# A change to a kernel

A Trainium2 kernel in raw Bass. Each change is traced through the code before it is run; then its result is given, and at the end why.

## The inputs

From the reference program:

~~~python
kernel_name = 'mk_perceiver_d2_seqx_r8_117eb7'
~~~

The reference program's inputs, by name, type and shape:

~~~text
x: float32 [2, 128, 128]
ctx_1024: float32 [2, 2048, 128]
mask_BxS2_ik0: int32 [2, 2048]
L0_xattn_Wq: float32 [128, 128]
L0_xattn_bq: float32 [128]
L0_xattn_Wk: float32 [128, 128]
L0_xattn_bk: float32 [128]
L0_xattn_Wv: float32 [128, 128]
L0_xattn_bv: float32 [128]
L0_xattn_Wo: float32 [128, 128]
L0_xattn_bo: float32 [128]
L0_attn_Wq: float32 [128, 128]
L0_attn_Wk: float32 [128, 128]
L0_attn_Wv: float32 [128, 128]
L0_attn_Wo: float32 [128, 128]
L0_ffn_Wr: float32 [128, 8]
L0_ffn_br: float32 [8]
L0_ffn_W1: float32 [8, 128, 512]
L0_ffn_b1: float32 [8, 512]
L0_ffn_W2: float32 [8, 512, 128]
L0_ffn_b2: float32 [8, 128]
L1_xattn_Wq: float32 [128, 128]
L1_xattn_Wkv: float32 [128, 256]
L1_xattn_Wproj: float32 [128, 128]
L1_xattn_bproj: float32 [128]
L1_attn_W_in: float32 [128, 512]
L1_attn_b_in: float32 [512]
L1_attn_conv_w: float32 [256, 1, 4]
L1_attn_conv_b: float32 [256]
L1_attn_W_bc: float32 [256, 512]
L1_attn_b_bc: float32 [512]
L1_attn_log_decay: float32 [256]
L1_attn_W_out: float32 [256, 128]
L1_attn_b_out: float32 [128]
L1_ffn_w_gate: float32 [512, 128]
L1_ffn_w_up: float32 [512, 128]
L1_ffn_w_down: float32 [128, 512]
~~~

## The kernel

This version passes the check below. Parts that the changes do not touch are left out, as marked.

~~~python
import concourse.bass as bass
from concourse import mybir
from contextlib import ExitStack
import numpy as np
ALU = mybir.AluOpType
ACT = mybir.ActivationFunctionType
AX = mybir.AxisListType
F32 = mybir.dt.float32
BF16 = mybir.dt.bfloat16
I32 = mybir.dt.int32
U32 = mybir.dt.uint32
P = 128
B = 2
H, DH = 16, 8
G = 4
J = H // G
CTX = 2048
NT = CTX // P
NS = 2
E, SLOTS, CAP = 8, 32, 20
HC = 4
EPS = 1e-5
SCALE = DH ** -0.5
NEG = -1e30
ZEROED = 13
MAGIC = 1.5 * 2 ** 23
def columns(**widths):
    at, out = 0, {}
    for name, w in widths.items():
        out[name] = (at, at + w)
        at += w
    return out, at
FIRST, FIRST_W = columns(wq=P, wk=P, wv=P, bq=1, bk=1, ctx=B * P)
CONST, CONST_W = columns(ident=P, causal=P, before=P, cos=P, sin=P, delta=J, slot=SLOTS, tile=1, batch=B, expert=E, group=G)
CONSTB, CONSTB_W = columns(ident=P, causal=P, before=P)
SELF, SELF_W = columns(wq=P, wqs=P, wk=P, wks=P, wv=P, wo=G * P)
ROWS, ROWS_W = columns(bv=P, bo=P, br=E, bproj=P, bout=P)
MOE, MOE_W = columns(wr=E, b1=E * HC, b2=2 * P)
CROSS, CROSS_W = columns(wq=P, wk=P, wv=P, wo=G * P)
SCAN, SCAN_W = columns(win=4 * P, bin=4, cw=8, cb=2, bbc=4, ld=2, wout=2 * P, wbc=8 * P)
FFN, FFN_W = columns(gate=4 * P, up=4 * P, down=4 * P)
def program(nc, d):
    with ExitStack() as ctx:
        def sb(name, shape, dt=F32):
            return ctx.enter_context(nc.sbuf_tensor(name, shape, dt))
        def ps(name, shape, dt=F32):
            return ctx.enter_context(nc.psum_tensor(name, shape, dt))
        made = {}
        def sem(name):
            if name not in made:
                made[name] = ctx.enter_context(nc.semaphore(name))
            return made[name]
        X = sb("X", [P, B, P])
        first = sb("first", [P, FIRST_W])
# ... lines 55 to 65 left out
        mask = sb("mask", [B * NT, P], I32)
        def part(t, table, name):
            a, b = table[name]
            return t[:, a:b]
        def tile(t, b):
            return t[:, b * P:(b + 1) * P]
        ident = part(const, CONST, "ident")
        identb = part(constb, CONSTB, "ident")
        delta = part(const, CONST, "delta")
        group = part(const, CONST, "group")
        ones = sb("ones", [P, P])
# ... lines 77 to 84 left out
        xnT = sb("xnT", [P, B * P])
        QZ = sb("QZ", [P, B, G, P])
        KT = sb("KT", [P, P])
        QT = sb("QT", [P, P])
        rope = sb("rope", [P, 2, 2, P])
        KB = sb("KB", [P, B, J, P])
        KBx = sb("KBx", [P, B * NS, J, P])
        VA = sb("VA", [P, B, H, 32])
        VB = sb("VB", [P, B, H, 32])
        VX = sb("VX", [P, B * NS, H, 32])
        MX = sb("MX", [P, B * G, J])
        PR = sb("PR", [P, 4, NS * J, P])
        PT = sb("PT", [P, 4, NS * J, P])
        OQ = sb("OQ", [P, G * P])
        OD = sb("OD", [P, H, 32])
        rden = sb("rden", [P, H])
        ON = sb("ON", [P, B, G, P])
        keepm = sb("keepm", [B * NT, P])
        act32 = sb("act32", [B * NT, 1])
        actv = sb("actv", [B * NT, 1])
        actb = sb("actb", [B * NT, B])
# ... lines 106 to 109 left out
        ids = sb("ids", [1, B, NT], I32)
# ... lines 111 to 117 left out
        ctxS = sb("ctxS", [P, B * NS, P])
        maskS = sb("maskS", [1, B * NS, P], I32)
# ... lines 120 to 185 left out
        S = ps("S", [P, 4, 512])
        T = ps("T", [P, 2, 512])
        O = ps("O", [P, 512])
        D = ps("D", [P, 512])
        block = ctx.enter_context(nc.Block())
        @block.sync
        def _(e):
            e.dma_start(X[:, :, :], d["x"].rearrange("b t c -> t b c")).then_inc(sem("x_in"), 16)
            e.dma_start(first[:, :], d["first"]).then_inc(sem("first_in"), 16)
            e.dma_start(mask[:, :], d["mask"].rearrange("b (j k) -> (b j) k", k=P)).then_inc(sem("mask_in"), 16)
            e.dma_start(rows[:, :], d["rows"]).then_inc(sem("rows_in"), 16)
            e.dma_start(woA[:, :, :], d["woA"]).then_inc(sem("woA_in"), 16)
            e.dma_start(selfw[:, :], d["selfw"]).then_inc(sem("self_in"), 16)
            e.dma_start(cross[:, :], d["cross"]).then_inc(sem("cross_in"), 16)
            e.wait_ge(sem("list_made"), 1)
            for b in range(B):
                for s in range(NS):
                    t = e.value_load(ids[0:1, b, s:s + 1], min_val=0, max_val=NT - 1)
                    e.dma_start(ctxS[:, b * NS + s, :],
                                d["ctxT"][:, b, bass.ds(t * P, P)]).then_inc(sem("ctxS_in"), 16)
                    e.dma_start(maskS[:, b * NS + s, :],
                                d["mask"][b:b + 1, bass.ds(t * P, P)]).then_inc(sem("maskS_in"), 16)
            e.dma_start(moe[:, :], d["moe"]).then_inc(sem("moe_in"), 16)
            for i in range(4):
                e.dma_start(w1[:, 2 * i:2 * i + 2, :], d["w1"][:, 2 * i:2 * i + 2, :]).then_inc(sem(f"w1_in{i}"), 16)
            for i in range(2):
                e.dma_start(w2[:, 16 * i:16 * i + 16, :],
                            d["w2"][:, 16 * i:16 * i + 16, :]).then_inc(sem(f"w2_in{i}"), 16)
            e.dma_start(scanw[:, :], d["scanw"]).then_inc(sem("scan_in"), 16)
            e.dma_start(ffn[:, :], d["ffn"]).then_inc(sem("ffn_in"), 16)
            with e.If(e.value_load(most[0:1, 0:1], min_val=0, max_val=NT) > NS):
                for b in range(B):
                    n = e.value_load(cnti[0:1, b:b + 1], min_val=0, max_val=NT)
# ... lines 219 to 222 left out
                            e.dma_start(gctx[:, :], d["ctxT"][:, b, bass.ds(t * P, P)]).then_inc(sem(f"gctx_in{b}"), 16)
                            e.dma_start(gmask[:, :], d["mask"][b:b + 1, bass.ds(t * P, P)]).then_inc(sem(f"gmask_in{b}"), 16)
# ... lines 225 to 229 left out
        def _(e):
            e.memset(neghalf[:, :], -0.5).then_inc(sem("pool_const"), 1)
            e.memset(ones[:, :], 1.0).then_inc(sem("pool_const"), 1)
            e.memset(twos[:, :], 2.0).then_inc(sem("pool_const"), 1)
            e.memset(onesb[:, :], 1.0).then_inc(sem("pool_const"), 1)
# ... lines 235 to 240 left out
            def power(n):
                for b in range(B):
                    e.wait_ge(sem("veps"), B * n + b + 1)
                    e.tensor_tensor(rstd[:, b:b + 1], veps[:, b:b + 1], neghalf[:, 0:1], ALU.pow).then_inc(sem("rstd"), 1)
# ... lines 245 to 247 left out
            power(2)
            e.wait_ge(sem("scan_in"), 16)
            e.tensor_scalar(bgh[:, :], part(scanw, SCAN, "bin")[:, 2:4], 0.5, None, ALU.mult).then_inc(sem("bgh"), 1)
            e.wait_ge(sem("avec"), 1)
            e.wait_ge(sem("pool_zero"), 5)
            for ct in range(2):
                for b in range(B):
                    e.tensor_copy(decay[:, ct, b, 1:P],
                                  avec[:, 2 + ct:3 + ct].to_broadcast([P, P - 1])).then_inc(sem("decay"), 1)
            power(3)
            e.wait_ge(sem("wscale"), 1)
            for m in range(3):
                w = ffn[:, m * HC * P:(m + 1) * HC * P]
                if m:
                    e.wait_ge(sem("w_round"), 3 * m)
                e.tensor_scalar(wtmp[:, :], w, wscale[:, m:m + 1], MAGIC, ALU.mult, ALU.add).then_inc(sem("w_round"), 1)
                e.wait_ge(sem("w_round"), 3 * m + 1)
                e.tensor_scalar(wtmp[:, :], wtmp[:, :], MAGIC, 1.0, ALU.subtract, ALU.min).then_inc(sem("w_round"), 1)
# ... lines 266 to 270 left out
        def _(e):
            e.dma_start(const[:, :], d["const"]).then_inc(sem("const_in"), 16)
            e.wait_ge(sem("const_in"), 16)
            e.activation(constb[:, :], const[:, 0:CONSTB_W], ACT.Copy).then_inc(sem("constb"), 1)
            def softmax(p, ns):
                def exps(i):
                    e.wait_ge(sem(p + "shifted"), i + 1)
                    t = PR[:, i % 4, 0:ns * J, :]
                    e.activation(t, t, ACT.Exp).then_inc(sem(p + "exp"), 1)
                def evac(i):
                    for s in range(ns):
                        u = i * ns + s
                        e.wait_ge(sem(p + "transposed"), u + 1)
                        if i >= 4:
                            e.wait_ge(sem(p + "pv"), i - 3)
                        e.activation(PT[:, i % 4, s * J:(s + 1) * J, :], T[:, u % 2, :].rearrange("p (j k) -> p j k", j=J),
                                     ACT.Copy).then_inc(sem(p + "pt"), 1)
                exps(0)
                for i in range(1, B * G):
                    exps(i)
                    evac(i - 1)
                evac(B * G - 1)
            def xn_transposed(n, b):
                e.wait_ge(sem("xn_t"), B * n + b + 1)
                e.activation(tile(xnT, b), T[:, b, 0:P], ACT.Copy).then_inc(sem("xnT"), 1)
# ... lines 296 to 299 left out
                             ACT.Copy).then_inc(sem("A_va"), 1)
            for b in range(B):
                xn_transposed(0, b)
            softmax("A_", 1)
            for b in range(B):
                xn_transposed(1, b)
                e.wait_ge(sem("B_v"), b + 1)
                e.activation(VB[:, b, :, 0:DH], T[:, b, P:2 * P].rearrange("p (h d) -> p h d", d=DH),
                             ACT.Copy).then_inc(sem("B_va"), 1)
            softmax("B_", 1)
            for b in range(B):
                xn_transposed(2, b)
            e.wait_ge(sem("C_lg"), 1)
            e.activation(lg[:, :, :], lg[:, :, :], ACT.Exp).then_inc(sem("C_exp"), 1)
            e.wait_ge(sem("D_v"), 1)
            for s in range(B * NS):
                e.activation(VX[:, s, :, 0:DH], D[:, s * P:(s + 1) * P].rearrange("p (h d) -> p h d", d=DH),
                             ACT.Copy).then_inc(sem("D_va"), 1)
            e.wait_ge(sem("scan_in"), 16)
            e.activation(avec[:, 0:2], part(scanw, SCAN, "ld"), ACT.Exp).then_inc(sem("decay_exp"), 1)
            for b in range(B):
                e.wait_ge(sem("C_buf"), b + 1)
# ... lines 322 to 324 left out
            e.activation(combT[:, :, :, :].rearrange("p b h t -> p (b h t)"), D[:, :], ACT.Copy).then_inc(sem("C_cts"), 1)
            e.wait_ge(sem("ffn_in"), 16)
            for m in range(3):
                if m:
# ... lines 329 to 334 left out
                e.activation(t, t, ACT.Relu).then_inc(sem("C_h"), 1)
            for b in range(B):
                xn_transposed(3, b)
            softmax("D_", NS)
            with e.If(e.value_load(most[0:1, 0:1], min_val=0, max_val=NT) > NS):
                for b in range(B):
                    n = e.value_load(cnti[0:1, b:b + 1], min_val=0, max_val=NT)
# ... lines 342 to 349 left out
            for ct in range(2):
                e.wait_ge(sem("E_u"), ct + 1)
                e.activation(upad[:, ct, :, 3:P + 3], S[:, ct, 0:B * P].rearrange("p (b t) -> p b t", b=B),
                             ACT.Identity, bias=part(scanw, SCAN, "bin")[:, ct:ct + 1]).then_inc(sem("E_up"), 1)
            e.wait_ge(sem("bgh"), 1)
            for ct in range(2):
                e.wait_ge(sem("E_g"), ct + 1)
                e.activation(thg[:, ct, :], S[:, 2 + ct, 0:B * P], ACT.Tanh, scale=0.5,
                             bias=bgh[:, ct:ct + 1]).then_inc(sem("E_thg"), 1)
            for ct in range(2):
                e.wait_ge(sem("E_conv"), ct + 1)
                e.activation(th[:, ct, :], conv[:, ct, :, :].rearrange("p b t -> p (b t)"), ACT.Tanh,
                             scale=0.5).then_inc(sem("E_th"), 1)
            for ct in range(2):
                e.wait_ge(sem("E_c"), ct + 1)
                e.activation(cT[:, ct, :], (O, D)[ct][:, 0:B * P], ACT.Identity, scale=0.5,
                             bias=part(scanw, SCAN, "bbc")[:, 2 + ct:3 + ct]).then_inc(sem("E_cs"), 1)
            for b in range(B):
                e.wait_ge(sem("F_gate"), 2 * b + 1)
                e.wait_ge(sem("F_ch"), 1)
                e.activation(thf[:, b, :], S[:, 2 * b, :], ACT.Tanh, scale=ch[:, b:b + 1]).then_inc(sem("F_th"), 1)
            for b in range(B):
                e.wait_ge(sem("F_hqt"), b + 1)
# ... lines 373 to 375 left out
        def _(e):
            count = [0]
            def link(ins):
                count[0] += 1
                ins.then_inc(sem("dve_step"), 1)
                e.wait_ge(sem("dve_step"), count[0])
            def residual(p, b, half=False):
                e.wait_ge(sem(p + "out"), b + 1)
                if half:
                    link(e.scalar_tensor_tensor(X[:, b, :], S[:, b, 0:P], 0.5, X[:, b, :], ALU.mult, ALU.add))
                else:
                    link(e.tensor_tensor(X[:, b, :], X[:, b, :], S[:, b, 0:P], ALU.add))
            def moments(b):
                link(e.bn_stats(stats[:, b, :], X[:, b, :]))
                link(e.bn_aggr(mv[:, b, :], stats[:, b, :]))
                e.tensor_scalar(veps[:, b:b + 1], mv[:, b, 1:2], EPS, None, ALU.add).then_inc(sem("veps"), 1)
            def normalise(n, b):
                e.wait_ge(sem("rstd"), B * n + b + 1)
                e.tensor_scalar(xn[:, b, :], X[:, b, :], mv[:, b, 0:1], rstd[:, b:b + 1], ALU.subtract,
                                ALU.mult).then_inc(sem("xn"), 1)
            def softmax(p, ns, scale_by=None, between=(), early=None):
                def shift(i):
                    g = i % G
                    k = g if ns == 1 else 2 * (g % 2)
                    sc = S[:, k:k + ns, :].rearrange("p s (j k) -> p s j k", j=J)
                    e.wait_ge(sem(p + "scores"), i + 1)
                    if ns == 1:
                        link(e.tensor_reduce(MX[:, i, :], sc[:, 0], AX.X, ALU.max))
                    else:
                        link(e.tensor_reduce(MX[:, i, :], sc.rearrange("p s j k -> p j s k"), AX.XY, ALU.max))
                    if i >= 4:
                        e.wait_ge(sem(p + "transposed"), (i - 3) * ns)
                    m = MX[:, i, :].unsqueeze(1).unsqueeze(3).to_broadcast([P, ns, J, P])
                    e.tensor_tensor(PR[:, i % 4, 0:ns * J, :].rearrange("p (s j) k -> p s j k", s=ns), sc, m,
                                    ALU.subtract).then_inc(sem(p + "shifted"), 1)
                def divide(b, bank, g0, g1, n):
                    w = (g1 - g0) * P
                    e.wait_ge(sem(p + "pv"), n)
                    q = OQ[:, 0:w].rearrange("p (c d) -> p c d", d=32)
                    h = (g1 - g0) * J
                    link(e.transpose(OQ[:, 0:w], bank[:, 0:w]))
                    link(e.reciprocal(rden[:, 0:h], q[:, :, DH]))
                    r = rden[:, 0:h].unsqueeze(2).to_broadcast([P, h, DH])
                    if scale_by is None:
                        link(e.tensor_tensor(OD[:, 0:h, 0:DH], q[:, :, 0:DH], r, ALU.mult))
                    else:
                        link(e.scalar_tensor_tensor(OD[:, 0:h, 0:DH], q[:, :, 0:DH], scale_by[:, b:b + 1], r, ALU.mult,
                                                    ALU.mult))
                    e.transpose(ON[:, b, g0:g1, :].rearrange("p g q -> p (g q)"),
                                OD[:, 0:h, :].rearrange("p h d -> p (h d)")).then_inc(sem(p + "on"), 1)
                for i in range(B * G):
                    shift(i)
                    if i == 1:
                        for work in between:
                            work()
                    if i == G + 1:
                        divide(0, O, 0, G, G)
                divide(1, D, 0, G - 1, 2 * G - 1)
                if early:
                    early()
                divide(1, O, G - 1, G, 2 * G)
            def first_batch(p, half=False):
                residual(p, 0, half)
                moments(0)
            def second_batch(p, n, half=False, meanwhile=None):
                normalise(n, 0)
                residual(p, 1, half)
                moments(1)
                if meanwhile:
                    meanwhile()
                normalise(n, 1)
            e.wait_ge(sem("x_in"), 16)
            def k_of_A():
                e.wait_ge(sem("const_in"), 16)
                e.wait_ge(sem("A_k"), 1)
                for b in range(B):
                    e.scalar_tensor_tensor(KB[:, b, :, :], S[:, 0, b * P:(b + 1) * P].unsqueeze(1).to_broadcast([P, J, P]),
                                           part(first, FIRST, "bk"), delta.unsqueeze(2).to_broadcast([P, J, P]),
                                           ALU.add, ALU.mult).then_inc(sem("A_kb"), 1)
            for b in range(B):
                moments(b)
            for b in range(B):
                normalise(0, b)
            k_of_A()
            def tile_list():
                e.wait_ge(sem("mask_in"), 16)
                link(e.tensor_scalar(keepm[:, :], mask[:, :], 0.0, None, ALU.not_equal))
                link(e.tensor_reduce(act32[:, :], keepm[:, :], AX.X, ALU.max))
                e.tensor_scalar(actv[:, :], part(const, CONST, "tile")[0:B * NT], act32[:, 0:1], None, ALU.mult).then_inc(sem("act"), 1)
                e.tensor_scalar(actb[:, :], part(const, CONST, "batch")[0:B * NT], act32[:, 0:1], None, ALU.mult).then_inc(sem("act"), 1)
                e.wait_ge(sem("act_t"), 1)
                e.tensor_copy(lstin[:, :, :].rearrange("p b j -> p (b j)"), D[0:1, 0:B * NT])
                e.tensor_copy(cnti[:, :], D[0:1, B * NT:B * NT + B])
                e.tensor_reduce(most[:, :], D[0:1, B * NT:B * NT + B], AX.X, ALU.max)
                link(e.tensor_copy(cnt[:, :], D[:, B * NT:B * NT + B]))
                for b in range(B):
                    link(e.max(lst[:, b, 0:8], lstin[:, b, :]))
                for b in range(B):
                    link(e.match_replace(lsttmp[:, b, :], lst[:, b, 0:8], lstin[:, b, :], 0.0))
                for b in range(B):
                    last = e.max(lst[:, b, 8:16], lsttmp[:, b, :])
                link(last)
                link(e.tensor_scalar(idf[:, :, :], lst[:, :, :], 1.0, 1.0, ALU.max, ALU.subtract))
                e.tensor_copy(ids[:, :, :], idf[:, :, :]).then_inc(sem("list_made"), 1)
                link(e.tensor_scalar(have[:, :, :], lst[:, :, 0:NS], 0.0, None, ALU.is_gt))
                link(e.tensor_scalar(anyk[:, :], cnt[:, :], 1.0, None, ALU.min))
                link(e.reciprocal(ranyk[:, :], anyk[:, :]))
                link(e.tensor_tensor(nanf[:, :], ranyk[:, :], anyk[:, :], ALU.mult))
            def spread(out, b, source, bias=None):
                q = source.unsqueeze(1).to_broadcast([P, G, P])
                m = group.unsqueeze(2).to_broadcast([P, G, P])
                if bias is None:
                    return e.tensor_tensor(out[:, b, :, :], q, m, ALU.mult)
                return e.scalar_tensor_tensor(out[:, b, :, :], q, bias, m, ALU.add, ALU.mult)
            for b in range(B):
                e.wait_ge(sem("A_q"), b + 1)
                spread(QZ, b, T[:, b, P:2 * P], part(first, FIRST, "bq")).then_inc(sem("A_qt"), 1)
            softmax("A_", 1, between=[tile_list], early=lambda: first_batch("A_"))
            second_batch("A_", 1)
            cs = const[:, CONST["cos"][0]:CONST["sin"][1]].rearrange("p (k t) -> p k t", k=2)
            def rotate(b):
                banks = (S[:, 0, :], S[:, 2, :]) if b == 0 else (O, D)
                for k, (bank, name, out) in enumerate(zip(banks, ("B_k", "B_q"), (KT, QT))):
                    e.wait_ge(sem(name), b + 1)
                    link(e.tensor_tensor(rope[:, k, :, :], bank[:, 0:2 * P].rearrange("p (k t) -> p k t", k=2), cs,
                                         ALU.mult))
                    link(e.tensor_tensor(out[:, :], rope[:, k, 0, :], rope[:, k, 1, :], ALU.add))
                    if k == 0:
                        e.tensor_tensor(KB[:, b, :, :], KT[:, :].unsqueeze(1).to_broadcast([P, J, P]),
                                        delta.unsqueeze(2).to_broadcast([P, J, P]), ALU.mult).then_inc(sem("B_kb"), 1)
                    else:
                        spread(QZ, b, QT[:, :]).then_inc(sem("B_qt"), 1)
            rotate(0)
            softmax("B_", 1, between=[lambda: rotate(1)], early=lambda: first_batch("B_"))
            def decay_vector():
                e.wait_ge(sem("decay_exp"), 1)
                link(e.tensor_scalar(avec[:, 0:2], avec[:, 0:2], 1.0, None, ALU.add))
                e.reciprocal(avec[:, 2:4], avec[:, 0:2]).then_inc(sem("avec"), 1)
            def keys_of_D():
# ... lines 515 to 517 left out
                        e.wait_ge(sem("maskS_in"), 16 * B * NS)
# ... lines 519 to 523 left out
                for t in range(B * NS):
                    e.tensor_tensor(KBx[:, t, :, :], O[:, t * P:(t + 1) * P].unsqueeze(1).to_broadcast([P, J, P]),
                                    delta.unsqueeze(2).to_broadcast([P, J, P]), ALU.mult).then_inc(sem("D_kb"), 1)
            second_batch("B_", 2)
            e.wait_ge(sem("C_logits"), 1)
            L = S[:, 2, 0:B * E].rearrange("p (b e) -> p b e", b=B)
# ... lines 530 to 562 left out
            for i in range(4):
                e.wait_ge(sem("C_hp"), i + 1)
                e.tensor_tensor(hid[:, 2 * i:2 * i + 2, :, :].rearrange("p e h s -> p (e h) s"),
                                S[:, i, :].rearrange("p (q s) -> p q s", q=2 * HC),
                                b1[:, 2 * HC * i:2 * HC * (i + 1)].unsqueeze(2).to_broadcast([P, 2 * HC, B * SLOTS]),
                                ALU.add).then_inc(sem("C_hb"), 1)
            e.wait_ge(sem("C_y"), 1)
            e.tensor_tensor(ysb[:, :, :, :].rearrange("p b h c -> p b (h c)"), O[:, :].rearrange("p (b n) -> p b n", b=B),
                            part(moe, MOE, "b2").unsqueeze(1).to_broadcast([P, B, 2 * P]), ALU.add).then_inc(sem("C_ys"), 1)
            first_batch("C_")
            def weight_scales():
                e.wait_ge(sem("F_wsum"), 1)
                link(e.tensor_scalar(wmean[:, :], D[:, 0:3], 1.0 / (HC * P * P), EPS, ALU.mult, ALU.max))
                e.reciprocal(wscale[:, :], wmean[:, :]).then_inc(sem("wscale"), 1)
            second_batch("C_", 3, meanwhile=weight_scales)
            for b in range(B):
                e.wait_ge(sem("D_q"), b + 1)
                spread(QZ, b, T[:, b, P:2 * P]).then_inc(sem("D_qt"), 1)
            def general(b):
                n = e.value_load(cnti[0:1, b:b + 1], min_val=0, max_val=NT)
                e.memset(gm[:, :], NEG).then_inc(sem(f"g_kvs{b}"), 1)
                e.memset(gV[:, :, DH:DH + 1], 1.0)
                e.memset(gacc[:, :, :], 0.0).then_inc(sem(f"g_acc{b}"), 1)
                e.drain()
                with e.Fori(0, NT) as i:
                    with e.If(n > i):
                        e.wait_ge(sem(f"gmask_in{b}"), i * 16 + 16)
                        e.tensor_scalar(gkeep[:, :], gmask[:, :], 0.0, None, ALU.not_equal)
                        e.drain()
                        e.tensor_scalar(gbias[0:1, :], gkeep[:, :], 1.0, -NEG, ALU.subtract, ALU.mult)
                        e.wait_ge(sem(f"g_kv{b}"), i + 1)
                        e.tensor_tensor(gKB[:, :, :], T[:, 0, 0:P].unsqueeze(1).to_broadcast([P, J, P]),
                                        delta.unsqueeze(2).to_broadcast([P, J, P]), ALU.mult)
                        e.tensor_copy(gV[:, :, 0:DH], T[:, 0, P:2 * P].rearrange("p (h d) -> p h d", d=DH))\
                            .then_inc(sem(f"g_kvs{b}"), 1)
                        e.wait_ge(sem(f"g_scores{b}"), i + 1)
                        sc = S[:, :, :].rearrange("p g (j k) -> p (g j) k", j=J)
                        e.tensor_reduce(gmt[:, :], sc, AX.X, ALU.max)
                        e.drain()
                        e.tensor_tensor(gmn[:, :], gmt[:, :], gm[:, :], ALU.max)
                        e.drain()
                        e.tensor_tensor(gal[:, :], gm[:, :], gmn[:, :], ALU.subtract)
                        e.drain()
                        e.tensor_copy(gm[:, :], gmn[:, :])
                        e.tensor_tensor(PR[:, 0:2, :, :].rearrange("p a j k -> p (a j) k"), sc,
                                        gmn[:, :].unsqueeze(2).to_broadcast([P, H, P]), ALU.subtract)\
                            .then_inc(sem(f"g_shift{b}"), 1)
                        for half in range(2):
                            e.wait_ge(sem(f"g_t{b}"), 2 * i + (half + 1))
                            e.tensor_copy(PT[:, half, :, :].rearrange("p j k -> p (j k)"),
                                          T[:, :, :].rearrange("p a n -> p (a n)")).then_inc(sem(f"g_ts{b}"), 1)
                        e.tensor_tensor(gsc[:, :, :], gacc[:, :, :], gal[:, :].unsqueeze(2).to_broadcast([P, H, DH + 1]),
                                        ALU.mult)
                        e.drain()
                        e.wait_ge(sem(f"g_pv{b}"), i + 1)
                        e.tensor_tensor(gacc[:, :, :], gsc[:, :, :],
                                        S[:, 0, 0:H * (DH + 1)].rearrange("p (h d) -> p h d", h=H), ALU.add)\
                            .then_inc(sem(f"g_acc{b}"), 1)
                        e.drain()
                e.reciprocal(grd[:, :], gacc[:, :, DH])
                e.drain()
                e.scalar_tensor_tensor(gpad[:, :, 0:DH], gacc[:, :, 0:DH], nanf[:, b:b + 1],
                                       grd[:, :].unsqueeze(2).to_broadcast([P, H, DH]), ALU.mult, ALU.mult)\
                    .then_inc(sem(f"g_pad{b}"), 1)
                e.wait_ge(sem(f"g_back{b}"), 1)
                e.tensor_copy(ON[:, b, :, :].rearrange("p g q -> p (g q)"), O[:, :]).then_inc(sem(f"g_on{b}"), 1)
# ... lines 629 to 646 left out
            for ct in range(2):
                e.wait_ge(sem("E_th"), ct + 1)
                e.scalar_tensor_tensor(su[:, ct, :], th[:, ct, :], 1.0, conv[:, ct, :, :].rearrange("p b t -> p (b t)"),
                                       ALU.add, ALU.mult).then_inc(sem("E_su"), 1)
            e.wait_ge(sem("decay"), 4)
            for ct in range(2):
# ... lines 653 to 663 left out
            e.wait_ge(sem("xn"), 12)
            def quantise(ins3, src, peak, scale, factor, tmp, out):
                link(e.tensor_scalar(peak, peak, EPS, None, ALU.max))
                link(e.reciprocal(scale, peak))
# ... lines 668 to 702 left out
        def _(e):
            def mm(out, lhsT, rhs, start=True, stop=True):
                return e.matmul(out, lhsT, rhs, start=start, stop=stop, skip_group_check=True)
            def norm_t(n, b):
                e.wait_ge(sem("xn"), B * n + b + 1)
                e.transpose(T[:, b, 0:P], xn[:, b, :], ident).then_inc(sem("xn_t"), 1)
            def softmax(p, ns, kb, v, bias, between=None, early=None):
                def scores(i):
                    b, g = divmod(i, G)
                    if g == 0:
                        e.wait_ge(sem(p + "kb"), (b + 1) * ns)
                        e.wait_ge(sem(p + "qt"), b + 1)
                    if ns == 1:
                        if i >= 4:
                            e.wait_ge(sem(p + "shifted"), i - 3)
                    elif i >= 2:
                        e.wait_ge(sem(p + "shifted"), i - 1)
                    for s in range(ns):
                        k = g if ns == 1 else 2 * (g % 2) + s
                        bias(S[:, k, :].rearrange("p (j k) -> p j k", j=J), b * ns + s)
                        last = mm(S[:, k, :], QZ[:, b, g, :], kb[:, b * ns + s, :, :].rearrange("p j k -> p (j k)"),
                                  start=False)
                    last.then_inc(sem(p + "scores"), 1)
                def turn(i):
                    e.wait_ge(sem(p + "exp"), i + 1)
                    if i == 0:
                        e.wait_ge(sem(p + "qt"), B)
                        e.wait_ge(sem(p + "va"), B * ns)
                    for s in range(ns):
                        u = i * ns + s
                        if u >= 2:
                            e.wait_ge(sem(p + "pt"), u - 1)
                        for j in range(J):
                            last = e.transpose(T[:, u % 2, j * P:(j + 1) * P], PR[:, i % 4, s * J + j, :], ident)
                        last.then_inc(sem(p + "transposed"), 1)
                def pv(i):
                    b, g = divmod(i, G)
                    e.wait_ge(sem(p + "pt"), (i + 1) * ns)
                    bank, c = (O, g) if b == 0 else (D, g)
                    if i == G and between:
                        e.wait_ge(sem("list_made"), 1)
                    if i == B * G - 1:
                        e.wait_ge(sem(p + "on"), 1)
                        bank, c = O, 0
                    for s in range(ns):
                        for j in range(J):
                            last = e.matmul(bank[32 * j:32 * j + 32, c * P:(c + 1) * P], v[:, b * ns + s, g * J + j, :],
                                            PT[:, i % 4, s * J + j, :], start=(s == 0), stop=(s == ns - 1),
                                            tile_position=(0, 32 * j), skip_group_check=True)
                    last.then_inc(sem(p + "pv"), 1)
                ahead = 4 if ns == 1 else 2
                for i in range(ahead):
                    scores(i)
                for i in range(B * G):
                    turn(i)
                    if i + ahead < B * G:
                        scores(i + ahead)
                    if i == 1 and between:
                        between()
                    if i:
                        pv(i - 1)
                if early:
                    early()
                pv(B * G - 1)
            def project(p, b, wo, brow):
                if brow is not None:
                    mm(S[:, b, 0:P], ones[0:1, :], brow, stop=False)
                for g in range(G):
                    e.wait_ge(sem(p + "on"), b + 1 if g < G - 1 or b == 0 else 3)
                    last = mm(S[:, b, 0:P], ON[:, b, g, :], wo[:, g * P:(g + 1) * P],
                              start=(g == 0 and brow is None), stop=(g == G - 1))
                last.then_inc(sem(p + "out"), 1)
            def causal(out, t):
                mm(out, identb, part(constb, CONSTB, "causal").unsqueeze(1).to_broadcast([P, J, P]), stop=False)
            def kept(out, t):
                mm(out, onesb[:, :], biasS[:, t, :].unsqueeze(1).to_broadcast([P, J, P]), stop=False)
            e.wait_ge(sem("first_in"), 16)
            fctx = part(first, FIRST, "ctx")
            mm(S[:, 0, 0:B * P], part(first, FIRST, "wk"), fctx).then_inc(sem("A_k"), 1)
            e.wait_ge(sem("pool_const"), 4)
            e.wait_ge(sem("rows_in"), 16)
            for b in range(B):
                mm(S[:, 1, b * P:(b + 1) * P], tile(fctx, b), part(first, FIRST, "wv"), stop=False)
                mm(S[:, 1, b * P:(b + 1) * P], ones[0:1, :], part(rows, ROWS, "bv"), start=False).then_inc(sem("A_v"), 1)
            e.wait_ge(sem("const_in"), 16)
            for b in range(B):
                norm_t(0, b)
            for b in range(B):
                e.wait_ge(sem("xnT"), b + 1)
                mm(T[:, b, P:2 * P], part(first, FIRST, "wq"), tile(xnT, b)).then_inc(sem("A_q"), 1)
            e.wait_ge(sem("constb"), 1)
            def active_tiles():
                e.wait_ge(sem("act"), 2)
                mm(D[0:1, 0:B * NT], actv[:, :], ident[0:B * NT, 0:B * NT])
                mm(D[:, B * NT:B * NT + B], ones[0:B * NT, :], actb[:, :]).then_inc(sem("act_t"), 1)
            def project_A(b):
                e.wait_ge(sem("woA_in"), 16)
                project("A_", b, woA[:, :, :].rearrange("p g c -> p (g c)"), part(rows, ROWS, "bo"))
            e.wait_ge(sem("A_va"), B)
            softmax("A_", 1, KB, VA, causal, between=active_tiles, early=lambda: project_A(0))
            project_A(1)
            e.wait_ge(sem("self_in"), 16)
            for b in range(B):
# ... lines 806 to 813 left out
            def project_B(b):
                project("B_", b, part(selfw, SELF, "wo"), None)
            softmax("B_", 1, KB, VB, causal, early=lambda: project_B(0))
            project_B(1)
            e.wait_ge(sem("moe_in"), 16)
            for b in range(B):
                norm_t(2, b)
# ... lines 821 to 825 left out
            e.wait_ge(sem("ctxS_in"), 16 * B * NS)
            mm(O[:, :], part(cross, CROSS, "wk"), ctxS[:, :, :].rearrange("p s k -> p (s k)")).then_inc(sem("D_k"), 1)
            for t in range(B * NS):
                last = mm(D[:, t * P:(t + 1) * P], ctxS[:, t, :], part(cross, CROSS, "wv"))
# ... lines 830 to 846 left out
            for i in range(4):
                e.wait_ge(sem(f"w1_in{i}"), 16)
                for k in range(2 * HC):
                    ex, hc = 2 * i + k // HC, k % HC
# ... lines 851 to 854 left out
            for h in range(2):
                e.wait_ge(sem("C_h"), 2 * h + 2)
                e.wait_ge(sem(f"w2_in{h}"), 16)
                for b in range(B):
                    q = 2 * b + h
# ... lines 860 to 881 left out
            def general(b):
                n = e.value_load(cnti[0:1, b:b + 1], min_val=0, max_val=NT)
                with e.Fori(0, NT) as i:
                    with e.If(n > i):
                        e.wait_ge(sem(f"gctx_in{b}"), i * 16 + 16)
                        e.wait_ge(sem(f"g_acc{b}"), i + 1)
                        mm(T[:, 0, 0:P], part(cross, CROSS, "wk"), gctx[:, :])
                        mm(T[:, 0, P:2 * P], gctx[:, :], part(cross, CROSS, "wv")).then_inc(sem(f"g_kv{b}"), 1)
                        e.wait_ge(sem(f"g_kvs{b}"), i + 2)
                        for g in range(G):
                            mm(S[:, g, :].rearrange("p (j k) -> p j k", j=J), onesb[:, :],
                               gbias[:, :].unsqueeze(1).to_broadcast([P, J, P]), stop=False)
                            last = mm(S[:, g, :], QZ[:, b, g, :],
                                      gKB[:, :, :].rearrange("p j k -> p (j k)"), start=False)
                        last.then_inc(sem(f"g_scores{b}"), 1)
                        e.wait_ge(sem(f"g_exp{b}"), i + 1)
                        for half in range(2):
                            if half:
                                e.wait_ge(sem(f"g_ts{b}"), 2 * i + 1)
                            for k in range(8):
                                last = e.transpose(T[:, k // 4, (k % 4) * P:(k % 4 + 1) * P], PR[:, half, k, :], ident)
                            last.then_inc(sem(f"g_t{b}"), 1)
                        e.wait_ge(sem(f"g_ts{b}"), 2 * i + 2)
                        for h in range(H):
                            last = mm(S[:, 0, h * (DH + 1):(h + 1) * (DH + 1)], PT[:, h // 8, h % 8, :], gV[:, h, :])
                        last.then_inc(sem(f"g_pv{b}"), 1)
                e.wait_ge(sem(f"g_pad{b}"), 1)
                for g in range(G):
                    last = e.transpose(O[:, g * P:(g + 1) * P],
                                       gpad[:, g * J:(g + 1) * J, :].rearrange("p j c -> p (j c)"), ident)
                last.then_inc(sem(f"g_back{b}"), 1)
                e.wait_ge(sem(f"g_on{b}"), 1)
# ... lines 914 to 964 left out
    def put(name, value):
        a, b = CONST[name]
        c[:, a:b] = value
# ... lines 968 to 983 left out
    def pack(table, width, parts, n=P):
        out = np.zeros((n, width), np.float32)
        for name, v in parts.items():
            a, b = table[name]
            out[:, a:b] = v
        return out
    def heads(w):
        out = np.zeros((J, 32, G, P), np.float32)
        out[:, 0:DH] = w.reshape(G, J, DH, P).transpose(1, 2, 0, 3)
        return out.reshape(P, G * P)
    def tiles(w, n):
        return w.reshape(n, P, -1).transpose(1, 0, 2).reshape(P, -1)
    def cols(v, n):
        return v.reshape(n, P).T
    ctxT = np.ascontiguousarray(i["ctx_1024"].transpose(2, 0, 1))
# ... lines 999 to 1027 left out
def kernel(**inputs):
    import concourse.bacc as bacc
    from concourse.bass_utils import run_bass_kernel_spmd
    nc = bacc.Bacc("TRN2", target_bir_lowering=False, num_devices=1)
    arrays = {f"in_{k}": v for k, v in layout({k: np.asarray(v) for k, v in inputs.items()}).items()}
    d = {k[3:]: nc.dram_tensor(k, v.shape, mybir.dt.from_np(v.dtype), kind="ExternalInput").ap()
         for k, v in arrays.items()}
    d["out"] = nc.dram_tensor("out_0", (B, P, P), F32, kind="ExternalOutput").ap()
    program(nc, d)
    r = run_bass_kernel_spmd(nc, [arrays], core_ids=[0])
    return r.results[0]["out_0"]
~~~

## The check

Each version is built for the chip and then run in the instruction-level simulator with its race detector on. The run must end, and the outputs must be finite and agree with the reference within bounds. A version can fail by a data race, a semaphore race, a deadlock, NaN or inf, wrong values, a read of memory that it has not written, or a refusal by the build. The simulator fills memory that was never written with NaN and refuses most reads of bytes that still belong to an earlier tile.

## Change 1, to the kernel above

~~~diff
--- before.py
+++ after.py
@@ -85,7 +85,8 @@
         xnT = sb("xnT", [P, B * P])
         QZ = sb("QZ", [P, B, G, P])
         KT = sb("KT", [P, P])
-        QT = sb("QT", [P, P])
+        QT = sb("QT", [P, B, P])
+        bqs = sb("bqs", [P, G])
         rope = sb("rope", [P, 2, 2, P])
         KB = sb("KB", [P, B, J, P])
         KBx = sb("KBx", [P, B * NS, J, P])
@@ -197,14 +198,6 @@
             e.dma_start(woA[:, :, :], d["woA"]).then_inc(sem("woA_in"), 16)
             e.dma_start(selfw[:, :], d["selfw"]).then_inc(sem("self_in"), 16)
             e.dma_start(cross[:, :], d["cross"]).then_inc(sem("cross_in"), 16)
-            e.wait_ge(sem("list_made"), 1)
-            for b in range(B):
-                for s in range(NS):
-                    t = e.value_load(ids[0:1, b, s:s + 1], min_val=0, max_val=NT - 1)
-                    e.dma_start(ctxS[:, b * NS + s, :],
-                                d["ctxT"][:, b, bass.ds(t * P, P)]).then_inc(sem("ctxS_in"), 16)
-                    e.dma_start(maskS[:, b * NS + s, :],
-                                d["mask"][b:b + 1, bass.ds(t * P, P)]).then_inc(sem("maskS_in"), 16)
             e.dma_start(moe[:, :], d["moe"]).then_inc(sem("moe_in"), 16)
             for i in range(4):
                 e.dma_start(w1[:, 2 * i:2 * i + 2, :], d["w1"][:, 2 * i:2 * i + 2, :]).then_inc(sem(f"w1_in{i}"), 16)
@@ -213,6 +206,14 @@
                             d["w2"][:, 16 * i:16 * i + 16, :]).then_inc(sem(f"w2_in{i}"), 16)
             e.dma_start(scanw[:, :], d["scanw"]).then_inc(sem("scan_in"), 16)
             e.dma_start(ffn[:, :], d["ffn"]).then_inc(sem("ffn_in"), 16)
+            e.wait_ge(sem("list_made"), 1)
+            for b in range(B):
+                for s in range(NS):
+                    t = e.value_load(ids[0:1, b, s:s + 1], min_val=0, max_val=NT - 1)
+                    e.dma_start(ctxS[:, b * NS + s, :],
+                                d["ctxT"][:, b, bass.ds(t * P, P)]).then_inc(sem("ctxS_in"), 16)
+                    e.dma_start(maskS[:, b * NS + s, :],
+                                d["mask"][b:b + 1, bass.ds(t * P, P)]).then_inc(sem("maskS_in"), 16)
             with e.If(e.value_load(most[0:1, 0:1], min_val=0, max_val=NT) > NS):
                 for b in range(B):
                     n = e.value_load(cnti[0:1, b:b + 1], min_val=0, max_val=NT)
@@ -272,7 +273,12 @@
             e.dma_start(const[:, :], d["const"]).then_inc(sem("const_in"), 16)
             e.wait_ge(sem("const_in"), 16)
             e.activation(constb[:, :], const[:, 0:CONSTB_W], ACT.Copy).then_inc(sem("constb"), 1)
-            def softmax(p, ns):
+            def queries(p, b, source, bias=None):
+                for g in range(G):
+                    last = e.activation(QZ[:, b, g, :], source, ACT.Identity, scale=group[:, g:g + 1],
+                                        bias=0.0 if bias is None else bias[:, g:g + 1])
+                last.then_inc(sem(p + "qt"), 1)
+            def softmax(p, ns, between=None):
                 def exps(i):
                     e.wait_ge(sem(p + "shifted"), i + 1)
                     t = PR[:, i % 4, 0:ns * J, :]
@@ -288,6 +294,8 @@
                 exps(0)
                 for i in range(1, B * G):
                     exps(i)
+                    if i == 1 and between:
+                        between()
                     evac(i - 1)
                 evac(B * G - 1)
             def xn_transposed(n, b):
@@ -300,13 +308,21 @@
                              ACT.Copy).then_inc(sem("A_va"), 1)
             for b in range(B):
                 xn_transposed(0, b)
+            e.wait_ge(sem("bqs"), 1)
+            for b in range(B):
+                e.wait_ge(sem("A_q"), b + 1)
+                queries("A_", b, T[:, b, P:2 * P], bqs)
             softmax("A_", 1)
             for b in range(B):
                 xn_transposed(1, b)
                 e.wait_ge(sem("B_v"), b + 1)
                 e.activation(VB[:, b, :, 0:DH], T[:, b, P:2 * P].rearrange("p (h d) -> p h d", d=DH),
                              ACT.Copy).then_inc(sem("B_va"), 1)
-            softmax("B_", 1)
+            def queries_B(b):
+                e.wait_ge(sem("B_qr"), b + 1)
+                queries("B_", b, QT[:, b, :])
+            queries_B(0)
+            softmax("B_", 1, between=lambda: queries_B(1))
             for b in range(B):
                 xn_transposed(2, b)
             e.wait_ge(sem("C_lg"), 1)
@@ -335,6 +351,9 @@
                 e.activation(t, t, ACT.Relu).then_inc(sem("C_h"), 1)
             for b in range(B):
                 xn_transposed(3, b)
+            for b in range(B):
+                e.wait_ge(sem("D_q"), b + 1)
+                queries("D_", b, T[:, b, P:2 * P])
             softmax("D_", NS)
             with e.If(e.value_load(most[0:1, 0:1], min_val=0, max_val=NT) > NS):
                 for b in range(B):
@@ -445,24 +464,23 @@
                     meanwhile()
                 normalise(n, 1)
             e.wait_ge(sem("x_in"), 16)
+            e.wait_ge(sem("const_in"), 16)
+            e.wait_ge(sem("first_in"), 16)
+            e.tensor_scalar(bqs[:, :], group, part(first, FIRST, "bq"), None, ALU.mult).then_inc(sem("bqs"), 1)
             def k_of_A():
                 e.wait_ge(sem("const_in"), 16)
                 e.wait_ge(sem("A_k"), 1)
                 for b in range(B):
-                    e.scalar_tensor_tensor(KB[:, b, :, :], S[:, 0, b * P:(b + 1) * P].unsqueeze(1).to_broadcast([P, J, P]),
+                    e.scalar_tensor_tensor(KB[:, b, :, :], O[:, b * P:(b + 1) * P].unsqueeze(1).to_broadcast([P, J, P]),
                                            part(first, FIRST, "bk"), delta.unsqueeze(2).to_broadcast([P, J, P]),
                                            ALU.add, ALU.mult).then_inc(sem("A_kb"), 1)
-            for b in range(B):
-                moments(b)
-            for b in range(B):
-                normalise(0, b)
-            k_of_A()
-            def tile_list():
+            def kept_tiles():
                 e.wait_ge(sem("mask_in"), 16)
                 link(e.tensor_scalar(keepm[:, :], mask[:, :], 0.0, None, ALU.not_equal))
                 link(e.tensor_reduce(act32[:, :], keepm[:, :], AX.X, ALU.max))
                 e.tensor_scalar(actv[:, :], part(const, CONST, "tile")[0:B * NT], act32[:, 0:1], None, ALU.mult).then_inc(sem("act"), 1)
                 e.tensor_scalar(actb[:, :], part(const, CONST, "batch")[0:B * NT], act32[:, 0:1], None, ALU.mult).then_inc(sem("act"), 1)
+            def tile_list():
                 e.wait_ge(sem("act_t"), 1)
                 e.tensor_copy(lstin[:, :, :].rearrange("p b j -> p (b j)"), D[0:1, 0:B * NT])
                 e.tensor_copy(cnti[:, :], D[0:1, B * NT:B * NT + B])
@@ -481,30 +499,29 @@
                 link(e.tensor_scalar(anyk[:, :], cnt[:, :], 1.0, None, ALU.min))
                 link(e.reciprocal(ranyk[:, :], anyk[:, :]))
                 link(e.tensor_tensor(nanf[:, :], ranyk[:, :], anyk[:, :], ALU.mult))
-            def spread(out, b, source, bias=None):
-                q = source.unsqueeze(1).to_broadcast([P, G, P])
-                m = group.unsqueeze(2).to_broadcast([P, G, P])
-                if bias is None:
-                    return e.tensor_tensor(out[:, b, :, :], q, m, ALU.mult)
-                return e.scalar_tensor_tensor(out[:, b, :, :], q, bias, m, ALU.add, ALU.mult)
-            for b in range(B):
-                e.wait_ge(sem("A_q"), b + 1)
-                spread(QZ, b, T[:, b, P:2 * P], part(first, FIRST, "bq")).then_inc(sem("A_qt"), 1)
-            softmax("A_", 1, between=[tile_list], early=lambda: first_batch("A_"))
+            for b in range(B):
+                moments(b)
+            kept_tiles()
+            for b in range(B):
+                normalise(0, b)
+            k_of_A()
+            tile_list()
+            softmax("A_", 1, early=lambda: first_batch("A_"))
             second_batch("A_", 1)
             cs = const[:, CONST["cos"][0]:CONST["sin"][1]].rearrange("p (k t) -> p k t", k=2)
             def rotate(b):
                 banks = (S[:, 0, :], S[:, 2, :]) if b == 0 else (O, D)
-                for k, (bank, name, out) in enumerate(zip(banks, ("B_k", "B_q"), (KT, QT))):
+                for k, (bank, name, out) in enumerate(zip(banks, ("B_k", "B_q"), (KT[:, :], QT[:, b, :]))):
                     e.wait_ge(sem(name), b + 1)
                     link(e.tensor_tensor(rope[:, k, :, :], bank[:, 0:2 * P].rearrange("p (k t) -> p k t", k=2), cs,
                                          ALU.mult))
-                    link(e.tensor_tensor(out[:, :], rope[:, k, 0, :], rope[:, k, 1, :], ALU.add))
+                    last = e.tensor_tensor(out, rope[:, k, 0, :], rope[:, k, 1, :], ALU.add)
                     if k == 0:
+                        link(last)
                         e.tensor_tensor(KB[:, b, :, :], KT[:, :].unsqueeze(1).to_broadcast([P, J, P]),
                                         delta.unsqueeze(2).to_broadcast([P, J, P]), ALU.mult).then_inc(sem("B_kb"), 1)
                     else:
-                        spread(QZ, b, QT[:, :]).then_inc(sem("B_qt"), 1)
+                        last.then_inc(sem("B_qr"), 1)
             rotate(0)
             softmax("B_", 1, between=[lambda: rotate(1)], early=lambda: first_batch("B_"))
             def decay_vector():
@@ -575,9 +592,6 @@
                 link(e.tensor_scalar(wmean[:, :], D[:, 0:3], 1.0 / (HC * P * P), EPS, ALU.mult, ALU.max))
                 e.reciprocal(wscale[:, :], wmean[:, :]).then_inc(sem("wscale"), 1)
             second_batch("C_", 3, meanwhile=weight_scales)
-            for b in range(B):
-                e.wait_ge(sem("D_q"), b + 1)
-                spread(QZ, b, T[:, b, P:2 * P]).then_inc(sem("D_qt"), 1)
             def general(b):
                 n = e.value_load(cnti[0:1, b:b + 1], min_val=0, max_val=NT)
                 e.memset(gm[:, :], NEG).then_inc(sem(f"g_kvs{b}"), 1)
@@ -706,7 +720,7 @@
             def norm_t(n, b):
                 e.wait_ge(sem("xn"), B * n + b + 1)
                 e.transpose(T[:, b, 0:P], xn[:, b, :], ident).then_inc(sem("xn_t"), 1)
-            def softmax(p, ns, kb, v, bias, between=None, early=None):
+            def softmax(p, ns, kb, v, bias, early=None):
                 def scores(i):
                     b, g = divmod(i, G)
                     if g == 0:
@@ -726,7 +740,8 @@
                 def turn(i):
                     e.wait_ge(sem(p + "exp"), i + 1)
                     if i == 0:
-                        e.wait_ge(sem(p + "qt"), B)
+                        if p != "B_":
+                            e.wait_ge(sem(p + "qt"), B)
                         e.wait_ge(sem(p + "va"), B * ns)
                     for s in range(ns):
                         u = i * ns + s
@@ -739,8 +754,9 @@
                     b, g = divmod(i, G)
                     e.wait_ge(sem(p + "pt"), (i + 1) * ns)
                     bank, c = (O, g) if b == 0 else (D, g)
-                    if i == G and between:
-                        e.wait_ge(sem("list_made"), 1)
+                    if i == 0:
+                        e.wait_ge(sem(p + "kb"), B * ns)
+                        e.wait_ge(sem(p + "qt"), B)
                     if i == B * G - 1:
                         e.wait_ge(sem(p + "on"), 1)
                         bank, c = O, 0
@@ -757,8 +773,6 @@
                     turn(i)
                     if i + ahead < B * G:
                         scores(i + ahead)
-                    if i == 1 and between:
-                        between()
                     if i:
                         pv(i - 1)
                 if early:
@@ -778,7 +792,7 @@
                 mm(out, onesb[:, :], biasS[:, t, :].unsqueeze(1).to_broadcast([P, J, P]), stop=False)
             e.wait_ge(sem("first_in"), 16)
             fctx = part(first, FIRST, "ctx")
-            mm(S[:, 0, 0:B * P], part(first, FIRST, "wk"), fctx).then_inc(sem("A_k"), 1)
+            mm(O[:, 0:B * P], part(first, FIRST, "wk"), fctx).then_inc(sem("A_k"), 1)
             e.wait_ge(sem("pool_const"), 4)
             e.wait_ge(sem("rows_in"), 16)
             for b in range(B):
@@ -791,15 +805,14 @@
                 e.wait_ge(sem("xnT"), b + 1)
                 mm(T[:, b, P:2 * P], part(first, FIRST, "wq"), tile(xnT, b)).then_inc(sem("A_q"), 1)
             e.wait_ge(sem("constb"), 1)
-            def active_tiles():
-                e.wait_ge(sem("act"), 2)
-                mm(D[0:1, 0:B * NT], actv[:, :], ident[0:B * NT, 0:B * NT])
-                mm(D[:, B * NT:B * NT + B], ones[0:B * NT, :], actb[:, :]).then_inc(sem("act_t"), 1)
+            e.wait_ge(sem("act"), 2)
+            mm(D[0:1, 0:B * NT], actv[:, :], ident[0:B * NT, 0:B * NT])
+            mm(D[:, B * NT:B * NT + B], ones[0:B * NT, :], actb[:, :]).then_inc(sem("act_t"), 1)
             def project_A(b):
                 e.wait_ge(sem("woA_in"), 16)
                 project("A_", b, woA[:, :, :].rearrange("p g c -> p (g c)"), part(rows, ROWS, "bo"))
             e.wait_ge(sem("A_va"), B)
-            softmax("A_", 1, KB, VA, causal, between=active_tiles, early=lambda: project_A(0))
+            softmax("A_", 1, KB, VA, causal, early=lambda: project_A(0))
             project_A(1)
             e.wait_ge(sem("self_in"), 16)
             for b in range(B):
~~~

### Trace

1. Hunks in diff order.
- `QT` becomes [P, B, P]; `bqs` [P, G] is new. Growth is 512 + 16 bytes per partition.
- Sync queue: the `list_made` wait and the ctxS/maskS loads move behind the moe, w1, w2, scanw and ffn loads.
- ACT: new `queries` writes QZ[:, b, g, :] four times and increments p+"qt". `softmax` gains `between`. Calls for A_ (from T, with `bqs`), B_ (from QT, after `B_qr`) and D_ (from T).
- DVE: early waits on const_in and first_in; `bqs` made; `k_of_A` reads O instead of S[:, 0]; `tile_list` split into `kept_tiles` and `tile_list`, both before softmax A_; `spread` removed; `rotate` writes QT[:, b, :] and increments `B_qr`; the D_ spread removed.
- PE: `turn(0)` drops the qt wait for B_; `pv(0)` waits on kb = B*ns and qt = B; the `list_made` wait goes; A_k writes O; the active-tile matmuls run before softmax A_.

2. Are the moved DMAs safe? The loads that now come first carry no wait, and each has its own semaphore. ctxS_in and maskS_in still reach 16*4 = 64. The loads after `list_made` need only DVE progress, and DVE reaches `list_made` with no need of ctxS. The buffers of the hidden declarations are not visible; named tensors entered on one stack stay separate. Closed.

3. Who writes `bqs`, and what does it hold? DVE waits const_in 16 and first_in 16, then `e.tensor_scalar(bqs[:, :], group, part(first, FIRST, "bq"), None, ALU.mult)`: [P, 4] times a [P, 1] scalar. ACT waits `bqs` at 1 before the first query. The Trainium skill's ScalarE page gives func(scale * in + bias), so the result is group*q + group*bq, which is (q + bq)*group as `spread` gave. Scale and bias columns [P, 1] are legal pointer operands, and ACT may read PSUM and write SBUF. ACT has itself waited on const_in for `group`. The arithmetic agrees.

4. Does one increment on the last of four activations cover the first three? The Trainium skill's PSUM page states that ScalarE queues are strict FIFO, and none of the four reads another's output. `scores(g = 0)` waits qt = b+1, which arrives with the fourth. Good.

5. Start-up order, run by hand. DVE: bqs, moments(0), moments(1), kept_tiles (act = 2), normalise(0, 0..1) (xn = 2), k_of_A waits A_k, tile_list waits act_t. PE: A_k into O, A_v into S[:, 1], norm_t needs xn 1 and 2, A_q needs xnT 1 and 2 from ACT, then constb, act 2, two matmuls into D, act_t. Of PE and DVE, ACT before xnT needs only A_v and xn_t. Is there a cycle? act comes before xn on DVE; act_t needs nothing that follows tile_list. ACT's queries need A_q 1 and 2, both ahead of act_t on PE. No cycle, and scores(0) then finds A_kb = 1 and A_qt = 1.

6. O in phase A: PE writes O for A_k, DVE reads it twice in `k_of_A`, and pv(0) overwrites it. pv(0), called in trip i = 1, waits `A_kb` at 2, so both reads have finished. S[:, 0] now has no earlier occupant; S[:, 1] is fenced by `e.wait_ge(sem("A_va"), B)`.

7. D in phase A: the `list_made` wait before pv(4) is gone. DVE reads D in lstin, cnti, most and cnt before shift(0). pv(4) follows A_pt 5, from exp 5, from shifted 5, all behind those reads on DVE, and the later `link` waits. Ordered without the removed wait. cnti and most reach the other engines' later value loads through the same chain, and the sync queue through `list_made`.

8. T in phase A: ACT reads T[:, b, P:2P]; the first later PE write is turn(0), which still waits A_qt = 2 because p is "A_". While ACT reads bank 0 of T, A_q for b = 1 writes the other bank. No collision.

9. Phase B, first trips. rotate(0): S[:, 0] to KT and KB (B_kb = 1); S[:, 2] to rope and QT[:, 0] (B_qr = 1). ACT queries_B(0) gives B_qt = 1. scores(0) waits both before the causal bias matmul touches S[:, 0], and PE order puts banks 1 to 3 behind it. So S[:, 2] has been read.
 PE then issues scores(0..3) and turn(0). turn(0) waits exp 1 and va 2, without qt. ACT: exps(0), exps(1) after shifted 2, then queries_B(1) waiting B_qr 2. DVE: shift(0), shift(1), rotate(1). rotate(1) needs B_k and B_q 2, issued by PE before softmax. QT[:, 1] gives B_qr 2, then B_qt 2, then ACT goes to evac(0), whose transposed 1 came from turn(0). PE scores(4) waits kb 2, qt 2, shifted 1: all arrive. No cycle.

10. What did the dropped qt wait in turn(0) protect? O and D are read by rotate(1). The first pv of B_ is pv(0) in trip i = 1, and it waits kb 2 (O read) and qt 2, which implies B_qr 2 (D read). T is covered by B_va 2. Covered by the new lines.

11. The lost `link` on the QT add: the add reads rope[:, 1], and rotate(1) rewrites it later. Links in shift(0) and shift(1) stand between on an in-order queue, so the earlier add has been passed. QT is split by b, so rotate(1) cannot overwrite what queries_B(0) reads. For k = 0, `link(last)` still precedes the KT read.

12. QZ write-after-read. queries B_ for b follow B_q, a matmul that PE issues after all A_ scores; the skill's TensorE page has matmuls completing in program order. D_ queries follow D_q, behind B_ scores. Ordered.

13. Phase D: turn(0) waits D_qt 2, so T reads by ACT precede the transposes. scores(0) overwrites S[:, 0] and S[:, 1], read by DVE in residual C_. D_q depends on xnT 7 and 8, hence xn 7 and 8, which DVE issues after both residuals and after weight_scales' read of D. D_kb reaches 4 by the `for t in range(B * NS)` loop, meeting pv(0)'s B*ns = 4. The printed part of keys_of_D shows that increment; the rest of it and PE's D_ call are left out. DVE's lost D_q wait guarded only the deleted spread; shift(0) waits on scores.

14. Forecast. No printed line shows a fault. The riskiest new access is PE's pv(0) of B_ writing O, and later D, while rotate(1) may still be reading them; `e.wait_ge(sem(p + "qt"), B)` with the kb wait in `pv` closes it. Values are unchanged by the move to ACT. The version is expected to pass, with hidden lines as the remaining doubt.

Verdict before the run: it passes the check (chance of passing: 88 in 100).

### Result

The version passed the check.

## Why change 1 passed

A near version failed with a data race:

~~~text
PsumBankConflict: PSUM bank conflict (core 0): PE WRITE(S) and the earlier DVE READ(S) both use PSUM bank 0, partitions 0-31, and nothing orders them: the earlier instruction is DVE instruction #15 and engine PE is only synchronized with DVE instructions through #14.
[cut]
~~~

From that version to this one:

~~~diff
--- before.py
+++ after.py
@@ -472,5 +472,5 @@
                 e.wait_ge(sem("A_k"), 1)
                 for b in range(B):
-                    e.scalar_tensor_tensor(KB[:, b, :, :], S[:, 0, b * P:(b + 1) * P].unsqueeze(1).to_broadcast([P, J, P]),
+                    e.scalar_tensor_tensor(KB[:, b, :, :], O[:, b * P:(b + 1) * P].unsqueeze(1).to_broadcast([P, J, P]),
                                            part(first, FIRST, "bk"), delta.unsqueeze(2).to_broadcast([P, J, P]),
                                            ALU.add, ALU.mult).then_inc(sem("A_kb"), 1)
@@ -756,4 +756,5 @@
                     bank, c = (O, g) if b == 0 else (D, g)
                     if i == 0:
+                        e.wait_ge(sem(p + "kb"), B * ns)
                         e.wait_ge(sem(p + "qt"), B)
                     if i == B * G - 1:
@@ -792,5 +793,5 @@
             e.wait_ge(sem("first_in"), 16)
             fctx = part(first, FIRST, "ctx")
-            mm(S[:, 0, 0:B * P], part(first, FIRST, "wk"), fctx).then_inc(sem("A_k"), 1)
+            mm(O[:, 0:B * P], part(first, FIRST, "wk"), fctx).then_inc(sem("A_k"), 1)
             e.wait_ge(sem("pool_const"), 4)
             e.wait_ge(sem("rows_in"), 16)
~~~

The place most likely to break is the second read of the A_k result in `k_of_A`. A_qt used to come from `spread` on DVE, issued after both KB writes, so the wait on `p + "qt"` in `scores(0)` covered both reads. Change 1 moves A_qt to ACT, whose queries wait only on `bqs` and `A_q`. The kb wait in `scores(0)` is (b + 1) * ns = 1, which covers only the b = 0 read.

The near version kept A_k in S[:, 0]. There `scores(0)` writes that bank while the b = 1 read may still be running. The message fits: counting DVE instructions from 1 (bqs 1, moments 6, kept_tiles 4, normalise 2), the KB writes are #14 and #15, and PE is synchronised only through #14. The message does not print the PE instruction; that it is `scores(0)` is likely.

The passing version puts A_k in O, whose next PE writer is `pv(0)`, and that waits `e.wait_ge(sem(p + "kb"), B * ns)`, which is 2, so both reads are over. O without that wait is not run. The rule, from the message and the code: a wait on a count covers only the instructions up to that increment. The Trainium skill's PSUM page makes use of one bank and quadrant by two engines at the same time a hardware error.

The trace in hindsight. Step 6 decided it: `pv(0)` "waits `A_kb` at 2", and S[:, 0] has no earlier occupant. That is the hazard the near version shows.

Step 13 is false in "xn 7 and 8, which DVE issues after both residuals": `normalise(n, 0)` issues xn 7 before `residual(p, 1, half)` and before `meanwhile()`; only xn 8 follows them.

Steps 9, 12 and 13 rest partly on left-out lines: where PE issues B_k, B_q and D_q. The pass settles in the simulator the doubts about PSUM order in phases B and D, not on the chip.

To carry over. When an operand's production moves to another engine, list which earlier reads its semaphore covered by that engine's order, and check that the remaining waits count every read of a PSUM bank before the bank's next writer.
